# A change to a kernel

A Trainium2 kernel in Tile. Each change is traced through the code before it is run; then its result is given, and at the end why.

## The inputs

From the reference program:

~~~python
kernel_name = 'mk_gps_d4_gnn_r16_1f8160'
~~~

The reference program's inputs, by name, type and shape:

~~~text
x: float32 [3125, 256]
src: int32 [50000]
dst: int32 [50000]
edge_weight: float32 [50000]
L0_gnn_W: float32 [256, 256]
L0_gnn_att_src: float32 [4, 64]
L0_gnn_att_dst: float32 [4, 64]
L0_gnn_bias: float32 [256]
L0_gnn_gamma: float32 [256]
L0_gnn_beta: float32 [256]
L0_mix_w_qkv: float32 [256, 768]
L0_mix_b_qkv: float32 [768]
L0_mix_kln_g: float32 [32]
L0_mix_kln_b: float32 [32]
L0_mix_vln_g: float32 [32]
L0_mix_vln_b: float32 [32]
L0_mix_w1: float32 [256, 256]
L0_mix_b1: float32 [256]
L0_mix_w2: float32 [256, 256]
L0_mix_b2: float32 [256]
L0_ffn_gate_w: float32 [256, 8]
L0_ffn_gate_b: float32 [8]
L0_ffn_W1: float32 [8, 256, 512]
L0_ffn_b1: float32 [8, 512]
L0_ffn_W2: float32 [8, 512, 256]
L0_ffn_b2: float32 [8, 256]
L1_gnn_c1_w1: float32 [256, 256]
L1_gnn_c1_b1: float32 [256]
L1_gnn_c1_w2: float32 [256, 256]
L1_gnn_c1_b2: float32 [256]
L1_gnn_c1_g: float32 [256]
L1_gnn_c1_b: float32 [256]
L1_gnn_bn1_g: float32 [256]
L1_gnn_bn1_b: float32 [256]
L1_gnn_c2_w1: float32 [256, 256]
L1_gnn_c2_b1: float32 [256]
L1_gnn_c2_w2: float32 [256, 256]
L1_gnn_c2_b2: float32 [256]
L1_gnn_c2_g: float32 [256]
L1_gnn_c2_b: float32 [256]
L1_gnn_bn2_g: float32 [256]
L1_gnn_bn2_b: float32 [256]
L1_mix_W_qkv: float32 [256, 384]
L1_mix_W_out: float32 [128, 256]
L1_mix_b_out: float32 [256]
L1_ffn_Wg: float32 [256, 8]
L1_ffn_bg: float32 [8]
L1_ffn_bias: float32 [8]
L1_ffn_W1: float32 [8, 256, 512]
L1_ffn_b1: float32 [8, 512]
L1_ffn_W2: float32 [8, 512, 256]
L1_ffn_b2: float32 [8, 256]
L2_gnn_W: float32 [256, 256]
L2_gnn_att_src: float32 [8, 32]
L2_gnn_att_dst: float32 [8, 32]
L2_gnn_bias: float32 [256]
L2_gnn_gamma: float32 [256]
L2_gnn_beta: float32 [256]
L2_mix_W_qkv: float32 [256, 768]
L2_mix_b_qkv: float32 [768]
L2_mix_W_out: float32 [256, 256]
L2_mix_b_out: float32 [256]
L2_ffn_attention_mask: float32 [8, 1, 1, 256]
L2_ffn_wr: float32 [256, 1]
L2_ffn_br: float32 [1]
L2_ffn_w1: float32 [256, 1024]
L2_ffn_b1: float32 [1024]
L2_ffn_w2: float32 [1024, 256]
L2_ffn_b2: float32 [256]
L3_gnn_W1: float32 [256, 512]
L3_gnn_b1: float32 [512]
L3_gnn_W2: float32 [512, 512]
L3_gnn_b2: float32 [512]
L3_gnn_W3: float32 [512, 256]
L3_gnn_b3: float32 [256]
L3_mix_wq: float32 [256, 256]
L3_mix_wk: float32 [256, 256]
L3_mix_wv: float32 [256, 256]
L3_mix_wo: float32 [256, 256]
L3_mix_bo: float32 [256]
L3_mix_ln_k_g: float32 [64]
L3_mix_ln_k_b: float32 [64]
L3_mix_ln_v_g: float32 [64]
L3_mix_ln_v_b: float32 [64]
L3_ffn_Wr: float32 [256, 8]
L3_ffn_br: float32 [8]
L3_ffn_ln_g: float32 [8, 256]
L3_ffn_ln_b: float32 [8, 256]
L3_ffn_W1: float32 [8, 256, 1024]
L3_ffn_b1: float32 [8, 1024]
L3_ffn_W2: float32 [8, 1024, 256]
L3_ffn_b2: float32 [8, 256]
~~~

## The kernel

This version passes the check below. Parts that the changes do not touch are left out, as marked.

~~~python
import math
from contextlib import ExitStack
import concourse.bass as bass
import concourse.tile as tile
from concourse import bass_isa, mybir
from concourse._compat import with_exitstack
from concourse.masks import make_identity
F32 = mybir.dt.float32
BF16 = mybir.dt.bfloat16
I32 = mybir.dt.int32
F32R = mybir.dt.float32r
AF = mybir.ActivationFunctionType
ALU = mybir.AluOpType
AX = mybir.AxisListType
ET = mybir.EngineType
PSUM = bass.MemoryType.PSUM
DRAM = bass.MemoryType.DRAM
P = 128
N = 3125
D = 256
NB = 25
NP = NB * P
# ... lines 23 to 27 left out
NS = 416
G = 4
NE = 8
ES = 56
DX = D + 4
# ... lines 33 to 36 left out
QS = NS // 4
RS = 16
NR = 40
# ... lines 40 to 48 left out
def bc(ap, shape):
    idx, full = [], []
    own = list(ap.shape)
    for n in shape:
        if n is None:
            idx.append(slice(None))
            full.append(own.pop(0))
        else:
            idx.append(None)
            full.append(n)
    assert not own
    return ap[tuple(idx)].to_broadcast(full)
class Net:
    def __init__(self, ctx, tc, a, out):
# ... lines 63 to 65 left out
        self.dram = ctx.enter_context(tc.tile_pool(name="dram", bufs=1, space=DRAM))
# ... lines 67 to 71 left out
        self.row = c.tile([P, 1], F32, name="row")
        nc.gpsimd.iota(self.row, pattern=[[0, 1]], base=0, channel_multiplier=1,
                       allow_small_or_imprecise_dtypes=True)
        self.before = c.tile([P, P], F32, name="before")
        nc.vector.tensor_scalar(self.before, self.cols, self.row, None, op0=ALU.is_lt)
        self.earlier = c.tile([P, P], F32, name="earlier")
        nc.vector.tensor_scalar(self.earlier, self.cols, self.row, None, op0=ALU.is_gt)
        self.real = c.tile([P, 1], F32, name="real")
        nc.vector.tensor_scalar(self.real, self.row, float(LAST), None, op0=ALU.is_lt)
# ... lines 81 to 87 left out
        self.ones = c.tile([P, P], F32, name="ones")
# ... lines 89 to 93 left out
        self.sent = self.dram.tile([NE * NP, DX], F32, name="sent")
# ... lines 95 to 103 left out
    def pool(self, name, bufs, space=None, side=None):
        more = {} if space is None else dict(space=space)
        return self.tc.tile_pool(name=name, bufs=bufs, side=side, reuse_waits="tile", **more)
# ... lines 107 to 116 left out
    def rows(self, pool, name):
# ... lines 118 to 120 left out
        self.nc.sync.dma_start(t, bass.AP(tensor=w.tensor, offset=w.offset, ap=[[0, P], [1, n]]))
        return t
    def edges(self):
        nc, tc, c = self.nc, self.tc, self.ec
        self.src = c.tile([P, NS], I32, name="src")
        self.dl = c.tile([P, NS], F32, name="dl")
        self.ew = c.tile([P, NS], F32, name="ew")
        self.blk = c.tile([1, NS], I32, name="blk")
        self.gathers = c.tile([1, 1], I32, name="gathers")
        self.counted = self.dram.tile([NP, NB * P], BF16, name="counted")
# ... lines 131 to 135 left out
        self.links = self.rc.tile([NE, 2, NS], F32, name="links")
        self.islast = self.rc.tile([P, NS], BF16, name="islast")
        self.listed = listed = self.dram.tile([NC * P, 4], F32, name="listed")
        with self.pool("edge", 1, side="right") as p:
            dst = p.tile([EP, EC], I32, name="dst")
            nc.sync.dma_start(dst, self.a["dst"])
            nxt = p.tile([EP, EC], I32, name="nxt")
# ... lines 143 to 146 left out
            srcs = p.tile([EP, EC], I32, name="srcs")
# ... lines 148 to 165 left out
            nc.vector.tensor_tensor(nf, rec[:, :, 1], nf, ALU.is_gt)
            nc.vector.tensor_reduce(bad[:EP], nf, axis=AX.X, op=ALU.add)
            badi = p.tile([1, 1], I32, name="badi")
            with self.pool("bad_ps", 1, PSUM) as ps:
                q = ps.tile([P, 1], F32, name="q")
                nc.tensor.matmul(q[0:1], bad, self.ones[:, 0:1], start=True, stop=True)
# ... lines 172 to 174 left out
            with tc.If(unsorted > 0):
                half = self.dram.tile([E, 4], F32, name="half")
                self.sort_by(rec, P, "low", half)
                with self.pool("again", 1) as ap:
# ... lines 179 to 185 stand in the diff
            lv = listed.rearrange("(c e) f -> c (e f)", e=P)
            nc.sync.dma_start(fl[:, 0, :], lv[:, 1:2].rearrange("c o -> o c"))
# ... lines 188 to 193 stand in the diff
            sf = p.tile([1, 2, NC + 1], F32, name="sf")
            nc.vector.tensor_copy(sf[:, 1, :NC], fli[:, 0, :])
            nc.vector.memset(sf[:, 1, NC:], 0.0)
            nc.vector.memset(sf[:, 0, 0:1], 0.0)
            k = p.tile([1, NC], F32, name="k")
            nc.vector.tensor_tensor(k, fli[:, 1, :], fli[:, 0, :], ALU.subtract)
# ... lines 200 to 204 left out
            for i in range(2):
                nc.tensor.matmul(sb[:, i, :NC + 1], self.ones[0:1, :n], sf[:, i, :], start=True, stop=True)
# ... lines 207 to 220 left out
            chunk = p.tile([n, 4], I32, name="chunk")
# ... lines 222 to 225 left out
            nc.vector.tensor_tensor(b, t, sfb[:, 0, :], ALU.subtract)
            nc.vector.tensor_tensor(b, b, sfb[:, 1, :], ALU.add)
            nc.vector.tensor_scalar(b, b, float(NB - 1), None, op0=ALU.min)
            low = p.tile([n, 4], F32, name="low")
            nc.vector.tensor_scalar(low, t, sb[:, 0, NC:NC + 1], FAR, op0=ALU.is_ge, op1=ALU.mult)
            nc.vector.scalar_tensor_tensor(low, b, float(P), low, op0=ALU.mult, op1=ALU.add)
            got = p.tile([n, 4, 4 * P], F32, name="got")
            for i in range(4):
                nc.gpsimd.indirect_dma_start(out=got[:, i, :], out_offset=None, in_=lv,
                                             in_offset=bass.IndirectOffsetOnAxis(ap=chunk[:, i:i + 1], axis=0))
            rows = p.tile([n, 3, 4, P], F32, name="rows")
            gv = got.rearrange("n i (e f) -> n i e f", f=4)
            for i in range(4):
                nc.vector.tensor_scalar(rows[:, 1, i, :], gv[:, i, :, 1], low[:, i:i + 1], float(P),
                                        op0=ALU.subtract, op1=ALU.min)
            nc.vector.tensor_scalar(rows[:, 1], rows[:, 1], -1.0, None, op0=ALU.max)
            nc.scalar.copy(rows[:, 0], gv[:, :, :, 0])
            nc.scalar.copy(rows[:, 2], gv[:, :, :, 2])
            trb = p.tile([n, 4, P], BF16, name="trb")
            nc.vector.tensor_copy(trb, rows[:, 1])
            nc.sync.dma_start(self.dl_rows.rearrange("(k t) e -> t k e", k=4), trb)
            si = p.tile([n, 4, P], I32, name="si")
            nc.vector.tensor_copy(si, rows[:, 0])
            for to, op, by in ((self.lo_rows, ALU.bitwise_and, 127), (self.hi_rows, ALU.logical_shift_right, 7),
                               (self.lo2_rows, ALU.bitwise_and, 255), (self.hi2_rows, ALU.logical_shift_right, 8)):
                ti = p.tile([n, 4, P], I32, name="ti", bufs=2)
# ... lines 252 to 255 left out
            for j, out in enumerate((self.src, self.dl, self.ew)):
                q = ps.tile([P, NS], F32, name="tr", bufs=2)
                for i in range(4):
                    nc.tensor.transpose(q[:, i * n:(i + 1) * n], rows[:, j, i, :], self.ident[:n, :n])
# ... lines 260 to 264 left out
            self.runs(ps, rows[:, 1], b)
    def runs(self, ps, dl, b):
        nc, tc, n = self.nc, self.tc, QS
        with self.pool("run", 1, side="right") as p:
            reset, pen = (self.marks[:, i] for i in range(2))
            later, earlier = (self.sides[:, i] for i in range(2))
            before = p.tile([n, 4, P], F32, name="before")
            nc.vector.tensor_scalar(before, dl, 0.0, None, op0=ALU.is_lt)
            after = p.tile([n, 4, P], F32, name="after")
# ... lines 274 to 324 left out
    def sort_by(self, rec, nk, what, to):
        nc, tc = self.nc, self.tc
        with self.pool("so", 1) as p, self.pool("so2", 2) as p2, \
# ... lines 328 to 341 left out
            after = p.tile([P, P], F32, name="after")
# ... lines 343 to 428 left out
    def feat(self, q, xT, s, n, w, f0, more=()):
# ... lines 430 to 433 left out
    def norm_group(self, p, ps, b, keep_xn=False, each=None, turn=True):
# ... lines 435 to 447 left out
        if each is not None:
            each(p, ps, b, xn)
    def norm_x(self, ps=None, **how):
        with self.pool("ln", 2) as p, ExitStack() as own:
            if ps is None:
# ... lines 453 to 458 left out
    def gather(self, out, table, t):
        self.nc.gpsimd.indirect_dma_start(
            out=out, out_offset=None, in_=table,
            in_offset=bass.IndirectOffsetOnAxis(ap=self.src[:, t:t + 1], axis=0))
    def one_hot(self, pool, g, cols=None, **more):
        oh = pool.tile([P, G, P], F32, name="oh", **more)
        self.nc.vector.tensor_tensor(oh, bc(self.dl[:, g * G:(g + 1) * G], [None, None, P]),
                                     bc(self.cols if cols is None else cols, [None, G, None]), ALU.is_equal)
# ... lines 467 to 469 left out
    def kept(self, pool, kept, g, n, dtype, name, **more):
        oh = pool.tile([P, n, P], dtype, name=name, **more)
        self.nc.sync.dma_start(oh.rearrange("p j d -> p (j d)"), kept[g * P:(g + 1) * P])
        return oh
    def add_to(self, agg, t, q, w):
        at = agg.rearrange("p t w -> p (t w)")[:, bass.ds(self.block_of(t, ET.DVE) * w, w)]
# ... lines 476 to 479 left out
    def gather_sum(self, pool, ps, table, w, agg, weighted=False, ahead=7, steps=None, again=False):
# ... lines 481 to 483 left out
        for g in range(NS // G):
# ... lines 485 to 492 left out
            elif weighted:
# ... lines 494 to 504 left out
            if steps is not None:
                with self.tc.issue_after(self.summed.ins):
                    next(steps, None)
        self.add_group(agg, g, sums.pop(g))
    def sum_group(self, ps, oh, msg, w):
        n = 512 // w or 1
        out = []
        for j in range(G):
            if j % n == 0:
                q = ps.tile([P, 512], F32, name="g", bufs=4)
            r = q[:, (j % n) * w:(j % n + 1) * w]
            self.summed = self.nc.tensor.matmul(r, oh[:, j, :], msg[j], start=True, stop=True)
            out.append(r)
        return out
    def source_terms(self, pool, al, H, ase, mxe):
        nc, tc = self.nc, self.tc
        kk = 2 if H > 4 else 1
        nh = (NB + kk - 1) // kk
        M = nh * H
        lo, hi = ((self.lo_rows, self.hi_rows), (self.lo2_rows, self.hi2_rows))[kk - 1]
        rows = self.dram.tile([H, NS, P], F32, name=f"terms{H}")
        BG, LG = 1, 2
        tab = self.dram.tile([NP, H], F32, name=f"tab{H}")
        nc.sync.dma_start(tab.rearrange("(t p) h -> p t h", p=P), al)
        with self.pool("st", 1) as p, self.pool("st2", 2) as p2, \
# ... lines 530 to 534 left out
            for k in range(kk):
                n = (NB - k + kk - 1) // kk
                nc.vector.tensor_copy(rest[:, k, :n, :], al[:, k::kk, :])
            rf = rest.rearrange("p k n h -> p k (n h)")
            for i in range(3):
                nc.vector.tensor_copy(t3[:, :, i, :], rf)
                if i < 2:
                    nc.vector.tensor_tensor(rf, rf, t3[:, :, i, :], ALU.subtract)
# ... lines 543 to 545 left out
            nc.vector.tensor_scalar(far[:, 1], dl, float(P), LOW, op0=ALU.is_ge, op1=ALU.mult)
            nc.vector.tensor_tensor(far[:, 0], far[:, 0], far[:, 1], ALU.add)
            own = p.tile([P, 1], I32, name="own")
            nc.gpsimd.iota(own, pattern=[[0, 1]], base=0, channel_multiplier=1)
            for t in range(3 * QS, NS):
                self.gather(ase[:, t, :], tab, t)
# ... lines 552 to 554 left out
            head = p.tile([P, 1], F32, name="head")
            nc.vector.scalar_tensor_tensor(head, mine, -float(H), self.row, op0=ALU.mult, op1=ALU.add)
            pick = p.tile([P, H], F32, name="pick")
            nc.vector.tensor_scalar(pick, self.cols[:, :H], head, None, op0=ALU.is_equal)
            which = p.tile([P, 2], F32, name="which")
            for k in range(kk):
                nc.vector.tensor_scalar(which[:, k:k + 1], self.row, float(k * P), None, op0=ALU.add)
            wides = {}
            def wide(rows, g, n, name):
                if g % LG == 0:
                    t = p2.tile([P, LG * G * P], BF16, name=name, bufs=3)
                    r = rows[g * G:(g + LG) * G]
                    nc.sync.dma_start(t[:n], bass.AP(tensor=r.tensor, offset=r.offset, ap=[[0, n], [1, LG * G * P]]))
                    wides[name] = t
                return wides[name][:, (g % LG) * G * P:(g % LG + 1) * G * P]
            def look_up(g):
                lw, hw = wide(lo, g, P, "lw"), wide(hi, g, M, "hw")
                oh = p2.tile([P, kk, G * P], BF16, name="ohl")
                for k in range(kk):
                    nc.vector.tensor_scalar(oh[:, k, :], lw, which[:, k:k + 1], None, op0=ALU.is_equal)
                q = ps.tile([P, G * P], F32, name="q1")
# ... lines 576 to 580 left out
            def select(g, hw, q):
# ... lines 582 to 589 left out
                if g % BG == BG - 1:
                    s, n = g // BG * BG * G, (g % BG + 1) * G
                    nc.scalar.dma_start(rows[:, s:s + n].rearrange("h t e -> h (t e)"), self._out[:, :n * P])
# ... lines 593 to 601 left out
            def scan(i):
                v = p.tile([QS, H, P], F32, name=f"v{i}")
                part = ase[:, i * QS:(i + 1) * QS, :]
                if i < 3:
                    nc.sync.dma_start(v, rows[:, i * QS:(i + 1) * QS].rearrange("h t e -> t h e"))
# ... lines 607 to 632 left out
            held = {}
            ng = 3 * QS // G
            for g in range(ng + 1):
                if g < ng:
                    held[g] = look_up(g)
                if g:
                    picked = select(g - 1, *held.pop(g - 1))
                done = g * G
                for i in range(2):
                    if (i + 1) * QS <= done - 3 * G < (i + 1) * QS + G:
                        scan(i)
                if g == (ng - 12 if H > 4 else ng):
                    with tc.issue_after(picked.ins):
                        scan(3)
# ... lines 647 to 660 left out
            for i in range(4):
                v = vals[i]
                for h0 in range(0, H, 4):
# ... lines 664 to 669 left out
                    nc.scalar.copy(mxe[:, i * QS:(i + 1) * QS, h0:h0 + 4],
                                   q[:, :4 * QS].rearrange("p (h t) -> p t h", h=4))
    def gat_weights(self, pool, pre, H):
        nc = self.nc
        w = pool.tile([P, 2, D + 2 * H], F32, name=pre + "W")
        nc.sync.dma_start(w[:, :, :D], self.a[pre + "W"].rearrange("(k p) f -> p k f", p=P))
        att = [self.rows(pool, pre + "att_src"), self.rows(pool, pre + "att_dst")]
        bias = pool.tile([3, D + 2 * H], BF16, name="bias")
        nc.vector.memset(bias[:, D:], 0.0)
        nc.sync.dma_start(bias[:, :D], self.split3(pool, self.a[pre + "bias"], D, pre + "bias_3d"))
        for s in range(2):
            pr = pool.tile([P, 2, D], F32, name="pr", bufs=1)
            nc.vector.tensor_tensor(pr, w[:, :, :D], bc(att[s], [None, 2, None]), ALU.mult)
            nc.vector.tensor_reduce(w[:, :, D + s * H:D + (s + 1) * H], pr.rearrange("p t (h c) -> p t h c", h=H),
                                    axis=AX.X, op=ALU.add)
        return w, bias
    def gat_head(self, pool, ps, pre, H, weights, al, room=None):
        nc = self.nc
        w, bias = weights
        htab = self.dram.tile([NP, D], F32, name=pre + "htab")
        for b in range(0, NB, BB):
            to = pool.tile([P, BB, D], F32, name="xl", bufs=2) if room is None else room[:, b:b + BB, :D]
            for t in range(b, b + BB):
# ... lines 693 to 695 left out
                    nc.tensor.matmul(q, self.xT[:, k, t * P:(t + 1) * P], w[:, k, :], start=False, stop=(k == 1))
                nc.scalar.copy(to[:, t - b, :], q[:, :D])
                nc.vector.tensor_copy(al[:, :, t, :], q[:, D:].rearrange("p (s h) -> p s h", s=2))
            nc.sync.dma_start(htab[b * P:(b + BB) * P].rearrange("(t p) f -> p t f", p=P), to)
# ... lines 700 to 706 stand in the diff
        agg = pool.tile([P, NB, W], F32, name="agg")
        al, htab = head or (pool.tile([P, 2, NB, H], F32, name="al"), None)
        both = pool.tile([P, NS, 2, H], F32, name="ase")
        if head is None:
            with self.pool("head", 1) as hp, self.pool("gat_ps", 3, PSUM) as ps:
                htab = self.gat_head(hp, ps, pre, H, self.gat_weights(hp, pre, H), al, agg)
        dm3 = pool.tile([P, NB, 2, H, 3], BF16, name="dm3")
        with self.pool("once", 1) as op:
            left = op.tile([P, NB, 2, H], F32, name="left")
            nc.vector.tensor_copy(left, al.rearrange("p s t h -> p t s h"))
            for i in range(3):
                nc.vector.tensor_copy(dm3[..., i], left)
                if i < 2:
                    nc.vector.tensor_tensor(left, left, dm3[..., i], ALU.subtract)
        self.source_terms(pool, al[:, 0], H, both[:, :, 0, :], both[:, :, 1, :])
        if head is not None:
            for b in range(0, NB, BB):
                nc.gpsimd.memset(agg[:, b:b + BB, :], 0.0)
        dmf = dm3.rearrange("p t s h k -> p (t s h k)")
        Z = 2
        ng = NS // G
        state = {}
        heads = agg[:, :, :D].rearrange("p t (h c) -> p t h c", h=H)
        with ExitStack() as own:
            steps = side(own)
# ... lines 732 to 734 left out
            pdt = [ps.tile([P, per, Z * G, 2, H, 3], F32, name=f"pd{i}") for i in range(2 // per)]
            pds = [t[:, i] for t in pdt for i in range(per)]
            room = 5 - len(pdt)
            def terms(k):
# ... lines 739 to 746 stand in the diff
                rows = pool.tile([P, n, 6 * H], BF16, name="stage")
                for j in range(n):
                    at = self.block_of(t0 + j, ET.Activation) * (6 * H)
                    nc.scalar.copy(rows[:, j, :], dmf[:, bass.ds(at, 6 * H)])
                state["pd", k] = pd, ohT, rows
            def look(k, i):
                pd, ohT, rows = state["pd", k]
                for j in range(i * G, (i + 1) * G):
                    nc.tensor.matmul(pd[:, j].rearrange("p s h k -> p (s h k)"), ohT[:, j, :], rows[:, j, :],
                                     start=True, stop=True)
            def weights(k):
# ... lines 758 to 761 left out
                mine = both[:, t0:t0 + n]
# ... lines 763 to 767 left out
                nc.vector.tensor_tensor(z, zs[:, :, 0, :], zs[:, :, 1, :], ALU.subtract)
# ... lines 769 to 776 left out
            def scale(g):
# ... lines 778 to 782 left out
                nc.vector.tensor_tensor(msg[:, :, D + H:D + 2 * H], both[:, g * G:(g + 1) * G, 1, :],
# ... lines 784 to 797 left out
            weights(0)
# ... lines 799 to 801 left out
            for g in range(ng + 1):
                if g < ng:
                    fetch(g)
                    k = g // Z
                    if g % Z == 0:
                        if k + 1 < ng // Z:
                            weights(k + 1)
                        if k + 2 < ng // Z:
                            terms(k + 2)
                    if k + 2 < ng // Z:
                        look(k + 2, g % Z)
                    scale(g)
                    sums(g)
                if g:
# ... lines 816 to 823 stand in the diff
        slots = 4 if H > 4 else 2
        own = room[:, :slots * BB * D].rearrange("p (k t f) -> p k t f", k=slots, f=D)
        at = slots * BB * D
        m, part, ws = (room[:, at + i * NB * H:at + (i + 1) * NB * H].rearrange("p (t h) -> p t h", h=H)
                       for i in range(3))
# ... lines 829 to 831 left out
        nc.sync.dma_start(gamma, bass.AP(tensor=g.tensor, offset=g.offset, ap=[[0, P], [1, D]]))
        if deg is not None:
            nc.vector.tensor_copy(deg, agg[:, :, D + 2 * H])
        nc.vector.tensor_scalar(none, agg[:, :, D + 2 * H], 1.0, -1.0, op0=ALU.min, op1=ALU.add)
        nc.vector.tensor_tensor(m, al[:, 0], bc(none, [None, None, H]), ALU.mult)
        nc.vector.tensor_tensor(m, agg[:, :, D + H:D + 2 * H], m, ALU.subtract)
        nc.vector.tensor_tensor(m, m, al[:, 1], ALU.add)
        nc.vector.scalar_tensor_tensor(m, m, 0.2, m, op0=ALU.mult, op1=ALU.max)
        nc.vector.tensor_tensor(ws, al[:, 0], al[:, 1], ALU.add)
        nc.vector.scalar_tensor_tensor(ws, ws, 0.2, ws, op0=ALU.mult, op1=ALU.max)
        nc.vector.tensor_tensor(ws, ws, m, ALU.subtract)
        nc.scalar.activation(ws, ws, AF.Exp)
        if tiny:
            nc.vector.scalar_tensor_tensor(part, agg[:, :, D:D + H], tiny, ws, op0=ALU.add, op1=ALU.add)
# ... lines 846 to 849 left out
        self.gat_end(pool, agg, heads, htab, H, own, part, ws, gamma, after)
    def gat_end(self, pool, agg, heads, htab, H, rooms, part, ws, gamma, after):
        nc = self.nc
        C = D // H
        then, between = after() if after is not None else (None, None)
        between = between or (lambda: None)
        for b in range(0, NB, BB):
            s = slice(b, b + BB)
            own = rooms[:, b // BB % rooms.shape[1]]
            nc.sync.dma_start(own, htab[b * P:(b + BB) * P].rearrange("(t p) f -> p t f", p=P))
            oh = own.rearrange("p t (h c) -> p t h c", h=H)
            few = BB if H == 4 else 2
            for t in range(few):
                for h in range(H):
                    nc.scalar.mul(oh[:, t, h, :], oh[:, t, h, :], ws[:, b + t, h:h + 1])
            if few < BB:
                nc.vector.tensor_tensor(oh[:, few:], oh[:, few:], bc(ws[:, b + few:b + BB], [None, None, None, C]),
# ... lines 867 to 871 left out
            mv, rs = self.stats(pool, lambda i: agg[:, b + i, :D], BB, "gat")
# ... lines 873 to 881 left out
            if then is not None:
                then(b)
    def add_rows(self, pool, *names):
        nc = self.nc
        s = self.rows(pool, names[0])
        for n in names[1:]:
            nc.vector.tensor_add(s, s, self.rows(pool, n))
# ... lines 889 to 924 left out
    def key_values(self, mw, mp, ps, w, bias, gb, hc, bd, nb=BB, apart=False):
        nc = self.nc
        ng = 512 // hc
# ... lines 928 to 932 left out
        if bias is not None:
            kv = mp.tile([P, nb, 512], F32, name="kv")
            left = kv[0:1, 0, :]
# ... lines 936 to 996 left out
        nc.vector.tensor_scalar(nbv, bv, float(N), None, op0=ALU.mult)
# ... lines 998 to 1015 left out
        pre = "L0_mix_"
# ... lines 1017 to 1055 left out
        pre = "L1_mix_"
# ... lines 1057 to 1102 left out
        pre = "L2_mix_"
# ... lines 1104 to 1215 left out
        pre = "L3_mix_"
# ... lines 1217 to 1244 left out
    def mixture(self, whole, mark, pre, names, kind, gate, gate_b, H, act, twice=False, affine=None):
# ... lines 1246 to 1252 left out
        run = p.tile([P, NE], F32, name="run")
# ... lines 1254 to 1257 left out
        has = {}
        def begin(own, ps=None):
            r1 = own.enter_context(self.pool("ro", 1, side="right"))
            r = own.enter_context(self.pool("ro2", 2, side="right"))
            few = ps
            if ps is None:
                few = own.enter_context(self.pool("ro_ps", 1, PSUM))
# ... lines 1265 to 1273 left out
        def route(b):
            r1, r, few, ps, xs, wg, bg, group = has["now"]
            mv, rs = self.stats(r, lambda i: self.x[:, b + i, :], BB, "ln")
            q = few.tile([P, 512], F32, name="mm")[:, :BB * NE].rearrange("p (i e) -> p i e", e=NE)
            rows = xs[:, b:b + BB, :D]
# ... lines 1279 to 1290 left out
            if twice:
                mv, rs = self.stats(r, lambda i: xn[:, i, :], BB, "l2")
                for i in range(BB):
                    self.normed(rows[:, i, :], xn[:, i, :], mv, rs, i)
            lg = r.tile([P, BB, NE], F32, name="lg")
# ... lines 1296 to 1308 left out
            q = few.tile([P, 512], F32, name="mm" if few is ps else "rk")[:, :2 * BB * NE].rearrange(
                "p (k i e) -> p k i e", k=2, e=NE)
            selr = sel.rearrange("p i e -> p (i e)")
            nc.tensor.matmul(q[:, 0].rearrange("p i e -> p (i e)"), self.earlier, selr, start=True, stop=True)
            nc.tensor.matmul(q[:, 1].rearrange("p i e -> p (i e)"), self.ones, selr, start=True, stop=True)
            pos = r.tile([P, BB, NE], F32, name="pos")
            for i in range(BB):
                nc.vector.tensor_tensor(pos[:, i, :], q[:, 0, i, :], run, ALU.add)
                nc.vector.tensor_tensor(run, run, q[:, 1, i, :], ALU.add)
# ... lines 1318 to 1322 left out
            both = r.tile([P, BB], F32, name="both")
            nc.vector.tensor_reduce(both, pos, axis=AX.X, op=ALU.add)
            nc.vector.tensor_tensor(at[:, :, 0], both, last, ALU.subtract)
            nc.vector.tensor_copy(at[:, :, 1], last)
            nc.vector.tensor_scalar(ids[:, b:b + BB, :], at, -1.0, None, op0=ALU.add)
            nc.vector.tensor_scalar(xs[:, b:b + BB, D + 2:], at, float(mark), None, op0=ALU.add)
            nc.vector.tensor_tensor(pos, pos, bc(last, [None, None, NE]), ALU.is_equal)
            nc.vector.tensor_tensor(pos, pos, c, ALU.mult)
            nc.vector.tensor_reduce(cw[:, b:b + BB, 1], pos, axis=AX.X, op=ALU.add)
            nc.vector.tensor_tensor(c, c, pos, ALU.subtract)
            nc.vector.tensor_reduce(cw[:, b:b + BB, 0], c, axis=AX.X, op=ALU.add)
            for i in range(BB):
                n = LAST if b + i == NB - 1 else P
                for k in range(2):
                    s = nc.gpsimd.indirect_dma_start(
                        out=self.sent,
                        out_offset=bass.IndirectOffsetOnAxis(ap=ids[:n, b + i, k:k + 1], axis=0),
                        in_=xs[:n, b + i, :], in_offset=None)
                    if b + i + k:
                        tc.declare_no_dep(s.ins, group=group, reason="every row has a place of its own")
                    tc.add_to_no_dep_group(group, s.ins)
        def rest():
            wp = whole.enter_context(self.pool("ew", 1))
            w2 = wp.tile([P, NE, nh * D], F32, name="w2")
            for e in range(NE):
# ... lines 1348 to 1351 left out
            with self.pool("own_ps", 1, PSUM) as few:
                ni = p.tile([P, NE], I32, name="ni")
                nc.vector.tensor_scalar(ni, run, 127.0, None, op0=ALU.add)
                nc.vector.tensor_scalar(ni, ni, 7, None, op0=ALU.logical_shift_right)
                nf = p.tile([P, NE], F32, name="nf")
                nc.vector.tensor_copy(nf, ni)
                zero = p.tile([P, NE], F32, name="zero")
                nc.vector.memset(zero, 0.0)
                st = p.tile([P, NE], F32, name="st")
                nc.vector.tensor_tensor_scan(st, nf, zero, 0.0, ALU.add, ALU.add)
                nc.vector.tensor_sub(st, st, nf)
                sl = p.tile([1, ES], F32, name="sl")
                nc.gpsimd.iota(sl, pattern=[[1, ES]], base=0, channel_multiplier=0,
                               allow_small_or_imprecise_dtypes=True)
                ex = p.tile([1, ES], F32, name="exf")
# ... lines 1367 to 1382 stand in the diff
                nc.vector.tensor_scalar(own, q, self.row, float(1 + mark), op0=ALU.add, op1=ALU.add)
                nc.vector.tensor_scalar(void, q, self.row, float(2 * NP), op0=ALU.add, op1=ALU.add)
                nc.vector.tensor_scalar(sl, sl, float(NB - 1), float(P), op0=ALU.min, op1=ALU.mult)
                exi = p.tile([1, ES], I32, name="exi")
                nc.vector.tensor_copy(exi, ex)
                rows_at = p.tile([1, ES], I32, name="rows_at")
                nc.vector.scalar_tensor_tensor(rows_at, ex, float(NP), sl, op0=ALU.mult, op1=ALU.add)
            lp = whole.enter_context(self.pool("mo2", 1, side="right"))
            b2 = lp.tile([3, NE * D], BF16, name="b2")
            nc.sync.dma_start(b2, b2d)
            with self.pool("sl3", 3) as s3, self.pool("sl2", 2) as s2, \
# ... lines 1394 to 1396 left out
                def load(t):
                    at = nc.values_load(rows_at[0:1, t:t + 1], engines=(ET.SP,), min_val=0,
                                        max_val=NE * NP - P, skip_runtime_bounds_check_because=PLACE_RANGE)
                    more = (ET.DVE,) if affine is not None else ()
                    e = nc.values_load(exi[0:1, t:t + 1], engines=(ET.PE, ET.SP) + more, min_val=0,
# ... lines 1402 to 1407 stand in the diff
                    nc.sync.dma_start(br, a[b1n][bass.ds(e * P, P), :])
                    q = pt.tile([P, 2, P], F32, name="tx")
                    for k in range(2):
                        nc.tensor.transpose(q[:, k, :], xr[:, k * P:(k + 1) * P], self.ident)
                    xe = s2.tile([P, 2, P], F32, name="xe")
                    if affine is None:
                        nc.vector.tensor_copy(xe, q)
                    else:
                        for k in range(2):
                            nc.vector.tensor_scalar(xe[:, k, :], q[:, k, :], lg[:, bass.ds(e * 2 + k, 1)],
                                                    lb[:, bass.ds(e * 2 + k, 1)], op0=ALU.mult, op1=ALU.add)
                    o, v = own[:, t:t + 1], void[:, t:t + 1]
                    to = s3.tile([P, 2], F32, name="to")
                    nc.vector.tensor_scalar(to, xr[:, D:D + 2], v, None, op0=ALU.subtract)
                    nc.vector.scalar_tensor_tensor(to, xr[:, D + 2:], o, to, op0=ALU.is_equal, op1=ALU.mult)
                    toi = s3.tile([P, 1], I32, name="toi", bufs=5)
# ... lines 1424 to 1439 left out
                def second(t):
# ... lines 1441 to 1443 left out
                    nc.tensor.matmul(q, self.ones3, b2[:, bass.ds(e * D, D)], start=True, stop=False)
                    for c in range(nh):
                        nc.tensor.matmul(q, d["hT"][:, c, :], w2f[:, bass.ds(e * (nh * D) + c * D, D)],
# ... lines 1447 to 1449 left out
                    s = nc.gpsimd.indirect_dma_start(
                        out=self.back, out_offset=bass.IndirectOffsetOnAxis(ap=d["to"][:, 0:1], axis=0),
                        in_=y, in_offset=None)
                    if t:
                        tc.declare_no_dep(s.ins, group=pre + "y", reason="every place has a row of its own")
                    tc.add_to_no_dep_group(pre + "y", s.ins)
                for t in range(ES + 2):
                    if t < ES:
                        load(t)
                    if 0 <= t - 1 < ES:
                        first(t - 1)
                    if 0 <= t - 2 < ES:
                        second(t - 2)
            back = self.back[:2 * NP].rearrange("(k t p) f -> p t k f", k=2, p=P)
# ... lines 1464 to 1478 left out
    def exps(self, pool, lg):
# ... lines 1480 to 1483 left out
        nc.vector.tensor_tensor(e, lg, bc(m, [None, None, n]), ALU.subtract)
# ... lines 1485 to 1496 left out
    def top2(self, pool, once, v):
# ... lines 1498 to 1500 left out
        nc.vector.tensor_tensor(gt, other, own, ALU.is_gt)
# ... lines 1502 to 1509 left out
    def layer0(self):
        with ExitStack() as whole:
            rest = []
            def after():
                begin, route, r = self.mixture(whole, 0, "L0_ffn_", ("W1", "b1", "W2", "b2"), "plain", "L0_ffn_gate_w",
                                        ["L0_ffn_gate_b"], 512, AF.Gelu)
                head = whole.enter_context(ExitStack())
                begin(head)
                rest.extend((head.close, r))
# ... lines 1519 to 1534 stand in the diff
        nc = self.nc
        mv = pool.tile([P, 2, 2], F32, name=name + "mv")
        for k in range(2):
            st = pool.tile([P, 7, 6], F32, name=name + "st")
# ... lines 1539 to 1549 left out
    def conv_head(self, pool, ps, i, src):
        nc = self.nc
        pre = f"L1_gnn_c{i}_"
# ... lines 1553 to 1555 left out
        tab = self.dram.tile([NP, D], F32, name=pre + "tab")
        agg = pool.tile([P, NB, D], F32, name="agg")
# ... lines 1558 to 1583 left out
    def layer1(self):
        nc, tc = self.nc, self.tc
        self.norm_x()
        with self.pool("rooms", 1) as c, self.pool("gnn", 1) as gw, self.pool("gnn2", 2) as gp, \
# ... lines 1588 to 1594 left out
            def loop(tab, agg, more, over=80, **how):
                def both():
                    for g in range(NS // G):
                        next(steps, None)
                        for _ in range((g + 1) * 80 // over - g * 80 // over):
                            next(more, None)
                        yield
                self.gather_sum(pool, ps, tab, D, agg, weighted=True, steps=both(), **how)
                for _ in more:
                    pass
            self.rooms = c.tile([P, NR, 2 * NB], BF16, name="rooms")
            self.run_blk = c.tile([1, NR], I32, name="run_blk")
# ... lines 1607 to 1609 left out
            with self.pool("sort", 1, side="right") as bp:
# ... lines 1611 to 1620 left out
            hp = own.enter_context(self.pool("res", 1, side="right"))
# ... lines 1622 to 1649 left out
    def layer2(self):
        self.norm_x()
        with ExitStack() as whole:
            then = []
            def after():
# ... lines 1655 to 1689 left out
    def ffn2(self, whole):
        nc, tc = self.nc, self.tc
        keep = N // 2 - 1
        pre = "L2_ffn_"
# ... lines 1694 to 1733 left out
        def rest():
# ... lines 1735 to 1739 left out
            with self.pool("rk", 1, side="right") as r, self.pool("rk2", 2, side="right") as r2, \
# ... lines 1741 to 1754 left out
                    b = r2.tile([P, nd], I32, name="bits")[:, :n]
# ... lines 1756 to 1783 left out
                both = r.tile([P, 2, NB], F32, name="both")
# ... lines 1785 to 1796 left out
                run = r.tile([P, 2, NB], F32, name="run")
# ... lines 1798 to 1854 left out
        nc.vector.scalar_tensor_tensor(s, s, float(RS), f, op0=ALU.mult, op1=ALU.add)
        nc.vector.tensor_tensor(slots, e, s, ALU.subtract)
        nc.vector.tensor_scalar(s, s, float(NS), None, op0=ALU.min)
# ... lines 1858 to 1863 left out
    def sorted_edges(self, p, ps, own, cols):
# ... lines 1865 to 1867 left out
        M = NB * n
        at, slots = (p.tile(s, t, name=x) for s, t, x in (([1, NR], I32, "at"), ([P, NR], F32, "slots")))
        ident, ones, less = (p.tile([P, P], BF16, name=x) for x in ("identb", "onesb", "lessb"))
# ... lines 1871 to 1909 left out
        for i in range(NR // RB):
# ... lines 1911 to 1914 left out
            run = p.tile([P, M], BF16, name="run")
# ... lines 1916 to 1952 left out
        H = 12
# ... lines 1954 to 1997 left out
        pre = "L3_gnn_"
# ... lines 1999 to 2141 left out
    def gcn3(self):
        nc, tc = self.nc, self.tc
        with self.pool("gnn", 1) as gw, self.pool("gnn2", 2) as gp:
# ... lines 2145 to 2148 left out
            tabs = [self.dram.tile([NP, n], F32, name=f"L3_tab{i}") for i, n in enumerate((256, 512, 256))]
            def store(i, b, n, rows):
                nc.sync.dma_start(tabs[i][b * P:(b + n) * P].rearrange("(t p) f -> p t f", p=P), rows)
            agg = gw.tile([P, NB, 512], F32, name="agg")
# ... lines 2153 to 2203 left out
    def layer3(self):
        nc, tc = self.nc, self.tc
        with ExitStack() as whole:
# ... lines 2207 to 2209 left out
            unfit = nc.values_load(self.gathers[0:1, 0:1], min_val=0, max_val=3 * P,
                                   skip_runtime_bounds_check_because="a count of rows, in three ways")
# ... lines 2212 to 2220 left out
            rest()
    def store(self):
        nc = self.nc
        o = self.out
# ... lines 2225 to 2231 stand in the diff
        self.long, self.short, self.names = long, short, names
    def tile(self, shape, dtype, name, **more):
        long = name in self.names or name.startswith("L")
        return (self.long if long else self.short).tile(shape, dtype, name=name, **more)
@with_exitstack
def tile_gps(ctx: ExitStack, tc: tile.TileContext, a: dict, out: bass.AP):
    net = Net(ctx, tc, a, out)
    net.deg = net.c.tile([P, NB], F32, name="deg")
    with net.pool("edges", 1) as net.ec:
        with net.pool("xT", 1) as net.xp:
            net.xT = net.xp.tile([P, 2, NP], F32, name="xT")
            last = net.layer3()
            with net.pool("runs", 1) as net.rc:
                net.edges()
# ... lines 2246 to 2253 stand in the diff
                for f in (net.layer1, net.ffn1):
                    f()
                next(last)
                net.layer2()
            next(last)
    for _ in last:
        pass
    net.store()
def laid_out(inputs):
# ... lines 2263 to 2265 left out
    a["x"] = np.concatenate([a["x"], np.zeros((NP - N, D), a["x"].dtype)])
# ... lines 2267 to 2294 left out
    for l in (0, 1, 3):
        b = a[f"L{l}_ffn_b1"]
        a[f"L{l}_ffn_b1"] = b.reshape(NE, -1, P).transpose(0, 2, 1).reshape(NE * P, -1)
# ... lines 2298 to 2315 left out
~~~

## The check

Each version is built for the chip and then run in the instruction-level simulator with its race detector on. The run must end, and the outputs must be finite and agree with the reference within bounds. A version can fail by a data race, a semaphore race, a deadlock, NaN or inf, wrong values, a read of memory that it has not written, or a refusal by the build. The simulator fills memory that was never written with NaN and refuses most reads of bytes that still belong to an earlier tile. Tile gives a tile its slot at its first write; tiles of one tag take their slots in the order in which the code first writes them, while other ready work may be reordered; a deadlock over slots is found when the kernel is built.

## Change 1, to the kernel above

~~~diff
--- before.py
+++ after.py
@@ -179,7 +179,7 @@
                     rec2 = ap.tile([EP, EC, 4], F32, name="rec2")
                     nc.sync.dma_start(rec2, half.rearrange("(p c) f -> p c f", c=EC))
                     self.sort_by(rec2, NB, "high", listed)
-    def slots(self):
+    def slots(self, then):
         nc, tc, listed = self.nc, self.tc, self.listed
         with self.pool("slot", 1, side="right") as p, self.pool("slot_ps", 1, PSUM) as ps:
             fl = p.tile([1, 2, NC], F32, name="fl")
@@ -188,6 +188,7 @@
             at = 4 * (P - 1) + 1
             nc.scalar.dma_start(fl[:, 1, :NC - 1], lv[:NC - 1, at:at + 1].rearrange("c o -> o c"))
             nc.scalar.dma_start(fl[:, 1, NC - 1:], listed[E - 1:E, 1:2])
+            then()
             fli = p.tile([1, 2, NC], I32, name="fli")
             nc.vector.tensor_copy(fli, fl)
             nc.vector.tensor_scalar(fli, fli, 7, None, op0=ALU.logical_shift_right)
@@ -700,7 +701,7 @@
             if room is not None:
                 nc.gpsimd.memset(room[:, b:b + BB, :], 0.0)
         return htab
-    def gat(self, pool, pre, H, tiny, side, deg=None, after=None, during=None, head=None):
+    def gat(self, pool, pre, H, tiny, side, deg=None, after=None, head=None):
         nc, tc = self.nc, self.tc
         C = D // H
         W = D + 2 * H + 1
@@ -739,8 +740,7 @@
                 t0, n = k * Z * G, Z * G
                 dr = pool.tile([P, n, P], BF16, name="dr", bufs=1)
                 rows = self.dl_rows[t0:t0 + n]
-                self.paced = nc.sync.dma_start(dr, bass.AP(tensor=rows.tensor, offset=rows.offset,
-                                                           ap=[[0, P], [P, n], [1, P]]))
+                nc.sync.dma_start(dr, bass.AP(tensor=rows.tensor, offset=rows.offset, ap=[[0, P], [P, n], [1, P]]))
                 ohT = pool.tile([P, n, P], BF16, name="ohT", bufs=1)
                 nc.vector.tensor_scalar(ohT, dr, self.row, None, op0=ALU.is_equal)
                 pd = pds[k % 2]
@@ -816,8 +816,6 @@
                     self.add_group(agg, g - 1, state.pop(("q", g - 1)))
                 if g % 6:
                     next(steps, None)
-                if g < ng and during is not None:
-                    during(g)
             for _ in steps:
                 pass
         room = both.rearrange("p t s h -> p (t s h)")
@@ -1367,16 +1365,28 @@
                 nc.vector.memset(ex, 0.0)
                 st0 = p.tile([1, ES], F32, name="st0")
                 nc.vector.memset(st0, 0.0)
+                more = wp.tile([1, NE], F32, name="more")
+                nc.vector.tensor_tensor(more[:, 1:], run[0:1, 1:], run[0:1, :NE - 1], ALU.subtract)
+                left = wp.tile([1, ES], F32, name="left")
+                nc.vector.tensor_scalar(left, sl, 0.0, run[0:1, 0:1], op0=ALU.mult, op1=ALU.add)
                 for e in range(1, NE):
                     s = st[0:1, e:e + 1]
                     nc.vector.scalar_tensor_tensor(ex, sl, s, ex, op0=ALU.is_ge, op1=ALU.add)
                     t = p.tile([1, ES], F32, name="stt")
                     nc.vector.tensor_scalar(t, sl, s, s, op0=ALU.is_ge, op1=ALU.mult)
                     nc.vector.tensor_tensor(st0, st0, t, ALU.max)
+                    t = p.tile([1, ES], F32, name="stt")
+                    nc.vector.tensor_scalar(t, sl, s, more[:, e:e + 1], op0=ALU.is_ge, op1=ALU.mult)
+                    nc.vector.tensor_tensor(left, left, t, ALU.add)
                 nc.vector.tensor_sub(sl, sl, st0)
+                nc.vector.scalar_tensor_tensor(left, sl, -float(P), left, op0=ALU.mult, op1=ALU.add)
                 place = st0
                 nc.vector.tensor_scalar(place, sl, float(P), None, op0=ALU.mult)
                 nc.vector.scalar_tensor_tensor(place, ex, float(NP), place, op0=ALU.mult, op1=ALU.add)
+                q = few.tile([P, ES], F32, name="left")
+                nc.tensor.matmul(q, self.ones[0:1, :], left, start=True, stop=True)
+                filled = wp.tile([P, ES], I32, name="filled")
+                nc.vector.tensor_scalar(filled, q, self.row, -1.0, op0=ALU.is_gt, op1=ALU.mult)
                 q = few.tile([P, ES], F32, name="own")
                 nc.tensor.matmul(q, self.ones[0:1, :], place, start=True, stop=True)
                 own, void = (p.tile([P, ES], F32, name=n) for n in ("own", "void"))
@@ -1402,6 +1412,8 @@
                                        max_val=NE - 1, skip_runtime_bounds_check_because=EXPERT_RANGE)
                     xr = s3.tile([P, DX], F32, name="xr", bufs=5)
                     nc.sync.dma_start(xr, self.sent[bass.ds(at, P), :])
+                    bits = xr.bitcast(I32)
+                    nc.vector.tensor_tensor(bits, bits, filled[:, t:t + 1].to_broadcast([P, DX]), ALU.bitwise_and)
                     w1 = s3.tile([P, 2, H], F32, name="w1", bufs=4)
                     nc.sync.dma_start(w1, w1d[bass.ds(e * D, D), :].rearrange("(k p) f -> p k f", p=P))
                     br = s3.tile([P, nh], F32, name="br", bufs=4)
@@ -1519,16 +1531,8 @@
                 return lambda b: all(True for _ in route(b)), None
             with self.pool("mix", 1) as mw, self.pool("gnn", 1) as gw, self.pool("gnn2", 2) as gp:
                 pool = Pools(gw, gp, GAT_ONE)
-                zeros = pool.tile([P, DX], F32, name="zeros")
-                self.nc.vector.memset(zeros, 0.0)
-                def empty(g):
-                    if g % 4 == 0 and g // 4 < NB:
-                        r = g // 4 * 8 * P
-                        with self.tc.issue_after(self.paced.ins):
-                            self.nc.sync.dma_start(self.sent[r:r + 8 * P].rearrange("(p k) f -> p k f", p=P),
-                                                   bc(zeros, [None, 8, None]))
                 self.gat(pool, "L0_gnn_", 4, 1e-16, lambda own: self.mix0(mw, own), deg=self.deg, after=after,
-                         during=empty, head=self.head0)
+                         head=self.head0)
             for f in rest:
                 f()
     def batch_norm(self, pool, h, g, b, name):
@@ -2225,7 +2229,7 @@
         for b in range(0, NB - 1, 6):
             nc.sync.dma_start(o[b * P:(b + 6) * P].rearrange("(t p) f -> p t f", p=P), self.x[:, b:b + 6, :])
         nc.sync.dma_start(o[(NB - 1) * P:N], self.x[:LAST, NB - 1, :])
-GAT_ONE = ("agg", "al", "ase", "dm3", "zeros")
+GAT_ONE = ("agg", "al", "ase", "dm3")
 CONV_ONE = ("agg",)
 class Pools:
     def __init__(self, long, short, names):
@@ -2246,8 +2250,8 @@
                 with net.pool("terms0", 1) as tp:
                     al = tp.tile([P, 2, NB, 4], F32, name="al0")
                     with net.pool("head", 1) as hp, net.pool("head_ps", 3, PSUM) as ps:
-                        weights = net.gat_weights(hp, "L0_gnn_", 4)
-                        net.slots()
+                        weights = []
+                        net.slots(lambda: weights.extend(net.gat_weights(hp, "L0_gnn_", 4)))
                         net.norm_x(ps, keep_xn=True)
                         net.head0 = al, net.gat_head(hp, ps, "L0_gnn_", 4, weights, al)
                     net.layer0()
~~~

### Trace

1. Hunks in order.
 - `slots` gains `then`, called after the three `fl` DMAs and before `fli`.
 - `gat` loses `during`, and `terms` loses the name `self.paced`; the DMA itself stays.
 - The `during(g)` call is gone.
 - `rest()` in `mixture` gains `more` [1,8], `left` [1,56] and `filled` [128,56] I32 in `wp`, a second `stt` per trip, and a PSUM tag `left` in `own_ps`.
 - `load(t)` gains a DVE `bitwise_and` over `xr`.
 - `layer0` loses `zeros`, `empty` and the 25 zeroing DMAs into `self.sent`; `GAT_ONE` loses a name.
 - `tile_gps` passes `gat_weights` through a lambda.

2. The lambda. `weights = []` is extended with the returned pair `(w, bias)`, so the list is `[w, bias]`, and `w, bias = weights` in `gat_head` unpacks it. `slots` calls `then()` once, before `gat_head` runs. `hp` is open around both calls, so its tiles outlive the right-side `slot` pool.

3. Can the new order hang? `gat_weights` writes `W`, the attention rows, `bias` and `pr` in `hp`. Its DMAs and DVE work read only inputs, `hp` tiles and the DRAM tile that `split3` returns. `pr` has `bufs=1`, and its second trip waits for the first `tensor_reduce`, which sits earlier on DVE. `fli` then waits for the `fl` DMAs, which precede everything from `then()` in code order. No edge runs from the weights back to `fli`, so there is no cycle.

4. Removed block. The old DMAs covered `r = g // 4 * 1024` for g // 4 = 0..24, which is 25600 rows, exactly NE*NP = 8*3200. The scatters waited for these writes. With the writes gone, that write-after-write pair vanishes too, and nothing printed uses it for another ordering. In printed lines `self.paced` had only `empty` as reader. What remains is that rows of `sent` not hit by a scatter are now never written in layer 0.

5. Who reads such rows? `nc.sync.dma_start(xr, self.sent[bass.ds(at, P), :])` brings in 128 rows of 260 words, and NaN arrives in unwritten ones. The next use is `bits = xr.bitcast(I32)` with a DVE `bitwise_and` in place, over all DX columns. The transposes and the `to` computation come after it on the same tile. So NaN passes to arithmetic only if a mask is wrong. The Trainium skill's page on DVE scalar operands and raw-bit mode says that AND is exact on the 32-bit lane in bit-vector mode. A NaN word AND 0 is +0.0, and a data word AND -1 keeps its bits.

6. Mask arithmetic. `left` starts as sl*0 + run[0]. For e = 1..7 the term (sl >= st[e]) * (run[e]-run[e-1]) is added. It telescopes to run[ex], because `ex` counts the same comparisons. Example: run = 300, 0, 130, ... gives blocks 3, 0, 2 and st = 0, 3, 3, 5.
 - Slot 0: left 300, local index 0, 300 > row for all 128 partitions.
 - Slot 2: local 2, left = 300-256 = 44, so rows 0..43 are kept.
 - Slot 3: both e=1 and e=2 pass, 300-300+130 = 130, local 0, all kept.
 - Slot 4: 130-128 = 2, rows 0 and 1 kept.
 - An empty expert is skipped correctly.

7. Last slots. Past expert 7's blocks, ex = 7 and the local index exceeds its blocks, so left <= 0 and nothing is kept. The clamp `min(NB - 1)` on `sl` comes after `left` is formed, so a clamped read of block 24 is masked by the unclamped index. `sl` is the local index at the new `scalar_tensor_tensor` because `nc.vector.tensor_sub(sl, sl, st0)` precedes it, and `st0` is overwritten as `place` only afterwards.

8. Are the first run[e] rows of every expert written? `self.earlier` gives the count before a row in its block, `run` the count before the block, and `run` is then raised by the block's total over `self.ones`. Places therefore fill 0..run[e]-1 densely. The scatter covers `:n`, with n = LAST in the final block, so the question is whether padding rows enter `sel`. The masking of `sel` is in left-out lines. `self.real` exists as row < LAST, but its use here is not printed. Padding rows carry the highest row numbers of the final block, and no printed line shows them counted.

9. Marker columns. An empty row becomes zeros in columns D..D+3. `own` is place + row + 1 + mark, at least 1, so `is_equal` gives 0 and `to` is 0, the same value zero-filled rows gave. Filled rows keep their markers exactly. In layers 1 and 3 a stale row is masked too.

10. Operand rules. `filled` reads `q` in PSUM as the only tensor input, with `self.row` as a pointer scalar. True gives -1.0, converted to int32 -1; false gives -0.0, converted to 0. Its output is in SBUF. The AND has two SBUF int32 inputs starting at partition 0, and `filled[:, t:t + 1].to_broadcast([P, DX])` matches [128,260]. Whether `bitcast` on a tile keeps dependency tracking is not printed; it is a view of the same bytes.

11. Unwritten bytes within the new tiles. `more[:, 0]` is never written, but the loop reads `more[:, e:e+1]` only for e >= 1. `left` and `filled` are wholly written. `left` reaches 128 partitions by a K=1 matmul with its own start and stop, the form already used for `place`. Its values are integers of a few thousand.

12. Slots. `stt` is requested twice a trip. The first is last read by the `max` before the second is written, and the second by the `add` before the next trip, all in DVE program order with a Tile wait if one buffer is shared. `filled` lives in `wp`, which stays open through `load`; it is not in a pool closed before the loop. In `load`, the local `more` is an engine tuple and does not overwrite the tile in `rest`.

13. PSUM. `own_ps` grows from one bank to two, for `left` and `own`, and closes before the slot loop. In layer 0 `head.close` runs before `r`, so routing banks are free. Any other open PSUM pools would be in unprinted lines. SBUF grows by under 1 KiB and loses `zeros`; no total can be formed.

14. Ordering of `load` against the scatters. Each scatter names `out=self.sent` in full, and its group exempts only scatters against each other. The dynamic read of `sent` therefore still depends on all of them. The DVE AND waits for the `xr` DMA, and the PE transposes wait for the AND.

15. Weighing. The riskiest new access is the DMA of never-written DRAM rows into `xr`; the in-place integer AND, with a mask whose counts telescope exactly, closes it before any arithmetic. Left over are a possible objection to the copy of NaN itself, hidden padding in `sel`, and one PSUM bank. None follows from printed lines, so the forecast is a pass.

Verdict before the run: it passes the check (chance of passing: 77 in 100).

### Result

The version produced NaN or inf.

~~~text
NonfiniteError: sent_86 has 26260 nan elements, 78.90625%
~~~

## Trying a fix

The message counts 26260 NaN elements of `sent_86`. The share 78.90625% makes the whole 33280 = 128*260, one `xr` block, and 26260/260 gives 101 unwritten rows beside 27 written ones. Step 5 sees NaN arrive and step 15 names the objection to copying it, then discounts it. The `bitwise_and` runs after the DMA, so no mask can make that read valid. Removing `empty` set it off. Two kinds of unwritten row are read: the tail of an expert's last block, and whole blocks fetched by slots past expert 7's blocks. This repair writes the tails and aims the surplus slots at written rows. Reading the bytes as integers would not cure the fault. Scattering zeros after routing leaves the gat loop free of zeroing.

~~~diff
--- before.py
+++ after.py
@@ -1393,9 +1393,23 @@
                 nc.vector.tensor_scalar(own, q, self.row, float(1 + mark), op0=ALU.add, op1=ALU.add)
                 nc.vector.tensor_scalar(void, q, self.row, float(2 * NP), op0=ALU.add, op1=ALU.add)
-                nc.vector.tensor_scalar(sl, sl, float(NB - 1), float(P), op0=ALU.min, op1=ALU.mult)
+                nc.vector.tensor_scalar(sl, sl, float(P), None, op0=ALU.mult)
+                nc.vector.scalar_tensor_tensor(sl, left, 0.0, sl, op0=ALU.min, op1=ALU.add)
+                nc.vector.tensor_scalar(sl, sl, float((NB - 1) * P), None, op0=ALU.min)
                 exi = p.tile([1, ES], I32, name="exi")
                 nc.vector.tensor_copy(exi, ex)
                 rows_at = p.tile([1, ES], I32, name="rows_at")
                 nc.vector.scalar_tensor_tensor(rows_at, ex, float(NP), sl, op0=ALU.mult, op1=ALU.add)
+                with self.pool("fill", 1) as fp:
+                    blank = fp.tile([P, DX], F32, name="blank")
+                    nc.vector.memset(blank, 0.0)
+                    tail = fp.tile([P, NE], F32, name="tail")
+                    nc.vector.tensor_scalar(tail, run, self.row, float(NP - 1), op0=ALU.add, op1=ALU.min)
+                    taili = fp.tile([P, NE], I32, name="taili")
+                    for e in range(NE):
+                        nc.vector.tensor_scalar(taili[:, e:e + 1], tail[:, e:e + 1], float(e * NP), None, op0=ALU.add)
+                    for e in range(NE):
+                        nc.gpsimd.indirect_dma_start(
+                            out=self.sent, out_offset=bass.IndirectOffsetOnAxis(ap=taili[:, e:e + 1], axis=0),
+                            in_=blank, in_offset=None)
             lp = whole.enter_context(self.pool("mo2", 1, side="right"))
             b2 = lp.tile([3, NE * D], BF16, name="b2")
~~~

Rows run[e] to run[e]+127 become zero, which covers every tail. A surplus slot starts at the smaller of run[7] and 3072, so its 128 rows are written too, and its mask stays zero. The clip at NP - 1 keeps the fill inside its expert; repeats there all write zero. The pool `fill` needs little over 1 KiB and closes before the slot pools open. Left-out padding handling and the ordering of eight more scatters are the remaining risks. Chance of passing: 77 in 100.

The patched version passed the check.

The pass confirms that the loads now read only written rows, which cures the fault; the patched version was not run on a chip. The new start of the surplus slots and the zero scatters were not tested apart. The eight scatters carry no `declare_no_dep`, so Tile orders them after one another, and they run in every mixture. The mask stays, but for tails the zero rows make it redundant. The patch thus brings back, after routing and for at most 128 rows of each expert, a part of the zeroing that the change removed.

## Why change 1 failed

The rule, taken from the message and the stated NaN fill, is that a DMA's source is checked when it is read. Before the change, 25 DMAs of 1024 rows had written every row of `sent` ahead of layer 0's loads. A chip should not be harmed (not run): a plain DMA copies bytes, and an AND with zero clears any pattern. Only the checker objects.

The trace in hindsight. The forecast was wrong. Step 5 reached the place. Its sentence that "NaN passes to arithmetic only if a mask is wrong" holds, but it was used as if only arithmetic were checked. Step 15 repeated this with "closes it before any arithmetic" and left the objection to the copy as a mere remainder. Its claim that "None follows from printed lines" is false for that objection.

The check as stated lists a read of memory the version has not written as a failure. Step 4 had already found that rows missed by a scatter are never written in layer 0. Every slot loads a full 128 rows, so a count that is not a multiple of 128 exposes such rows, and all ES = 56 slots are loaded whether or not blocks fill them. Those facts decided the case before the run.

The mask arithmetic in steps 6 and 7 recounts correctly, but it concerns values after the load and could not close a fault at the load. The same telescoped counts served the patched version, which uses `left` to choose where a surplus slot reads.

To carry over. When a change drops the initialisation of a DRAM table and masks the loaded tile instead, check whether the load itself covers unwritten rows: this simulator objects to the DMA's source, even where a bitwise mask would be exact on the chip.
